# A change to a kernel

A Trainium2 kernel in raw Bass. Each change is traced through the code before it is run; then its result is given, and at the end why.

## The inputs

The reference program's inputs, by name, type and shape:

~~~text
x: float32 [1250, 1024]
src: int32 [20000]
dst: int32 [20000]
L0_gnn_W: float32 [4, 1024, 256]
L0_gnn_a_l: float32 [4, 256]
L0_gnn_a_r: float32 [4, 256]
L0_ffn_rail_maker: float32 [4, 64, 16, 16]
L0_ffn_rail_up_proj: float32 [4, 64, 64, 16]
L0_ffn_w_cproj: float32 [1024, 16384]
L1_gnn_W: float32 [1024, 1024]
L1_gnn_b: float32 [1024]
L1_ffn_w1s: float32 [1024, 256]
L1_ffn_w2s: float32 [1024, 256]
L1_ffn_w3s: float32 [256, 1024]
L1_ffn_W1: float32 [8, 1024, 256]
L1_ffn_W2: float32 [8, 1024, 256]
L1_ffn_W3: float32 [8, 256, 1024]
L1_ffn_Wg: float32 [1024, 8]
~~~

## The kernel

This version passes the check below. Parts that the changes do not touch are left out, as marked.

~~~python
from contextlib import ExitStack
import concourse.bass as bass
from concourse import mybir
F32 = mybir.dt.float32
F32R = mybir.dt.float32r
F16 = mybir.dt.float16
I32 = mybir.dt.int32
U16 = mybir.dt.uint16
ALU = mybir.AluOpType
ACT = mybir.ActivationFunctionType
AX = mybir.AxisListType
NODES = 1250
DIM = 1024
EDGES = 20000
HEADS = 4
P = 125
TILES = NODES // P
# ... lines 18 to 21 left out
HEAD_F = DIM // HEADS
KT = DIM // 128
BANK = 512
# ... lines 25 to 33 left out
SLOPE = 0.2
# ... lines 35 to 39 left out
XN_UP = 256.0
# ... lines 41 to 50 left out
class Core:
# ... lines 52 to 54 left out
    def sb(self, name, shape, dt):
        return self.ctx.enter_context(self.nc.sbuf_tensor(f"{self.stage}_{name}", shape, dt))
    def ps(self, name, shape):
        return self.ctx.enter_context(self.nc.psum_tensor(f"{self.stage}_{name}", shape, F32))
    def sem(self, name):
        semaphore = self.nc.alloc_semaphore(f"{self.stage}_{name}")
        self.spent.append(semaphore)
        return semaphore
# ... lines 63 to 67 left out
    for half in range(2):
# ... lines 69 to 74 left out
def opening(nc, ident, room, counts, ct, cnt, deg, indeg, X_all, x, w, a_l, a_r, z_d, el, er, src, dst, maker, up, combs, scales, spare, eps):
# ... lines 76 to 78 left out
    with ExitStack() as ctx:
# ... lines 80 to 94 left out
        begin, before = c.sb("begin", [TILES, 1], F32), c.sb("before", [TILES, TILES], F32)
        low, low1, high = c.sb("low", [TILES, 1], F32), c.sb("low1", [TILES, 1], F32), c.sb("high", [TILES, 1], F32)
# ... lines 97 to 130 left out
        ps_count = c.ps("ps_count", [P, 3 * BANK])
        ps_t = c.ps("ps_t", [128, 3, BANK])
        ps_z = c.ps("ps_z", [P, 2, BANK])
# ... lines 134 to 158 left out
        with nc.Block() as block:
            @block.sync
            def _(sp):
# ... lines 162 to 171 left out
                for n, row in enumerate((a_l, a_r)):
                    sp.dma_start(rows[:, n, :], row.partition_broadcast(128)).then_inc(rows_in, 16)
# ... lines 174 to 187 left out
            def _(pool):
                nc.gpsimd.memset(ident[:], 0.0).then_inc(ident_zero, 1)
                pool.wait_ge(ident_zero, 1)
                nc.gpsimd.affine_select(out=ident[:], in_=ident[:], compare_op=ALU.not_equal, fill=1.0, base=0,
# ... lines 192 to 219 left out
            def _(dve):
# ... lines 221 to 252 left out
                nc.vector.tensor_scalar(low[:], low1[:], -1.0, float(CHUNKS - 1), ALU.mult, ALU.add).then_inc(step, 1)
                dve.wait_ge(step, 6)
                nc.vector.scalar_tensor_tensor(last[:], low[:], float(GROUP + 1), high[:], ALU.add, ALU.max).then_inc(step, 1)
                dve.wait_ge(step, 7)
                nc.vector.tensor_tensor(span[:], last[:], low[:], ALU.subtract).then_inc(step, 1)
# ... lines 258 to 261 left out
                nc.vector.tensor_copy(bounds[:, 0:1], low[:])
# ... lines 263 to 278 left out
                def spread(n, lo, hi):
                    dve.wait_ge(std_set, n + 1)
                    nc.vector.reciprocal(rstd[:, lo:hi], std[:, lo:hi]).then_inc(rstd_set, 1)
                    dve.wait_ge(rstd_set, n + 1)
# ... lines 283 to 341 left out
                def dots(t, half):
# ... lines 343 to 347 left out
                    for h in (2 * half, 2 * half + 1):
                        f = slice(h * HEAD_F, (h + 1) * HEAD_F)
                        for side_of, to in enumerate((el, er)):
# ... lines 351 to 356 left out
                spread(0, 0, 2)
# ... lines 358 to 368 left out
                spread(1, 2, 3)
                normalise(2)
                for t in range(1, TILES):
# ... lines 372 to 378 left out
                    if t == 1:
                        spread(2, 3, LATE)
                    if t == 4:
                        spread(3, LATE, TILES)
# ... lines 383 to 397 left out
            def _(pe):
                def turn(t):
# ... lines 400 to 404 left out
                    for k in range(KT):
                        mm = nc.tensor.transpose(ps_t[:, k // 4, (k % 4) * 128:(k % 4) * 128 + P], xn[:, k * 128:(k + 1) * 128],
                                                 ident[0:P, 0:P])
# ... lines 408 to 440 left out
                def turn_counts(t):
# ... lines 442 to 444 left out
                    for j in range(TILES):
                        mm = nc.tensor.transpose(ps_t[0:P, j // 4, (j % 4) * P:(j % 4 + 1) * P],
                                                 count_f[:, j * P:(j + 1) * P], ident[0:P, 0:P])
# ... lines 448 to 451 left out
                for a in range(2):
                    mm = nc.tensor.transpose(ps_z[0:HALF_C, 0, a * P:(a + 1) * P], dst_f[:, a * HALF_C:(a + 1) * HALF_C],
                                             ident[0:P, 0:P])
                mm.then_inc(ends_turned, 1)
                pe.wait_ge(ends_set, 1)
                for a in range(4):
                    mm = nc.tensor.transpose(ps_z[0:TILES, 1, a * HALF_C:(a + 1) * HALF_C],
                                             ends_col[:, a:a + 1].broadcast_to((HALF_C, TILES)), ident[0:HALF_C, 0:HALF_C])
# ... lines 460 to 496 left out
            def _(act):
                def root(n, lo, hi):
                    act.wait_ge(stat_set, 2 * n + 2)
                    nc.scalar.activation(std[:, lo:hi], mean_var[:, lo:hi, 1], ACT.Sqrt, bias=eps_down[:],
                                         scale=XN_UP ** -2).then_inc(std_set, 1)
# ... lines 502 to 506 left out
                def w_hi(k):
                    if k >= 2:
                        act.wait_ge(w_lo_set, k - 1)
                    nc.scalar.activation(wz_of[k]["hi"], wz[:, k, :], ACT.Copy, scale=w_up[:, 0:1].bitcast(F32)).then_inc(w_hi_set, 1)
                def x_hi(n):
# ... lines 512 to 514 left out
                    for h in range(2):
                        nc.scalar.copy(xt_of[n % 2]["hi"][:, 4 * h:4 * h + 4, :],
                                       ps_t[:, h, :].rearrange("p (k f) -> p k f", f=128)[:, :, 0:P]).then_inc(xt_hi_set, 1)
                def z_copy(t, half):
# ... lines 519 to 522 left out
                    nc.scalar.activation(z[:, half * BANK:(half + 1) * BANK], ps_z[:, half, :], ACT.Copy,
                                         scale=z_down[0:P, 0:1]).then_inc(z_set, 1)
                def count_turned(t):
                    act.wait_ge(turned, t + 1)
                    for j in range(TILES):
                        cp = nc.scalar.activation(ct[:, j, t * P:(t + 1) * P], ps_t[0:P, j // 4, (j % 4) * P:(j % 4 + 1) * P],
# ... lines 529 to 535 left out
                for b in range(2):
                    up_of = nc.scalar.activation(upb[:, :, b, :], up_c.rearrange("p o (h k) -> p (o h) k", h=HEADS), ACT.Copy,
                                                 scale=side[:, b:b + 1])
                up_of.then_inc(spread_set, 1)
                for r in range(8):
                    mk_of = nc.scalar.activation(mk[:, :, r, :], mk_c.rearrange("p o (h i) -> p (o h) i", h=HEADS), ACT.Copy,
                                                 scale=own[:, r, 0:1])
# ... lines 543 to 545 left out
                for t in range(TILES):
# ... lines 547 to 551 left out
                    if t == 0:
                        for o in range(OCTETS):
                            act.wait_ge(comb_sum, o + 1)
                            nc.scalar.copy(comb[:, o, :], ps_t[:, o % 3, :]).then_inc(comb_set, 1)
# ... lines 556 to 567 left out
                    elif t + 1 < TILES:
# ... lines 569 to 579 left out
                    if t == 1:
                        act.wait_ge(scale_step, 3)
                        nc.scalar.activation(combs["hi"][:].rearrange("p o h f -> p (o h f)"), comb.rearrange("p o f -> p (o f)"),
                                             ACT.Copy, scale=up_scale[:, 0:1].bitcast(F32)).then_inc(hi_set, 1)
def attention(nc, X, ident, ct, cnt, z_d, el, er, deg, dis, stat_parts, spare, mean_var, std, rstd, rstd_up, eps, ps, rows_d):
    HALF_T = TILES // 2
    HALF = HALF_T * P
    ZW = HEAD_F + 1
    DEEP = 4
    TAKE_LAG = 3
    BANKS = 8
    with ExitStack() as ctx:
        c = Core(nc, ctx, "att")
# ... lines 593 to 604 stand in the diff
        total, inv = c.sb("total", [P, BANKS], F32), c.sb("inv", [P, BANKS], F32)
        far = c.sb("far", [P, 1], F32)
        z_in = [c.sem(f"z_in{k}") for k in range(HEADS)]
        edgeless, maxed, cols_set = c.sem("edgeless"), c.sem("maxed"), c.sem("cols_set")
        rows_turned, rows_set, far_set = c.sem("rows_turned"), c.sem("rows_set"), c.sem("far_set")
        ones_set, root_set, dis_set = c.sem("ones_set"), c.sem("root_set"), c.sem("dis_set")
        no_edge = [spare[k][0:P, 0:NODES] for k in range(2)]
        junk = [spare[k][0:P, NODES:NODES + NODES // 2].bitcast(mybir.dt.bfloat16) for k in range(2)]
# ... lines 613 to 635 stand in the diff
            nc.vector.tensor_tensor_reduce(junk[to], row_a[:, h, :], no_edge[m % 2], 1.0, FAR,
# ... lines 637 to 643 stand in the diff
            nc.vector.tensor_tensor(top[at], max_el[at], er[at], ALU.add).then_inc(cols_set, 1)
            dve.wait_ge(cols_set, done + 1)
            nc.vector.scalar_tensor_tensor(peak[at], top[at], SLOPE, top[at], ALU.mult, ALU.max).then_inc(cols_set, 1)
            dve.wait_ge(cols_set, done + 2)
            nc.vector.tensor_tensor(col_a[at], er[at], peak[at], ALU.subtract).then_inc(cols_set, 1)
            nc.vector.scalar_tensor_tensor(col_b[at], er[at], SLOPE, peak[at], ALU.mult, ALU.subtract).then_inc(cols_set, 1)
        with nc.Block() as block:
            @block.sync
            def _(sp):
                for h in range(LAST):
                    rows_to(sp, zh[:, h, :, 0:HEAD_F], z_d.rearrange("(t p) (h f) -> p h t f", p=P, h=HEADS)[:, h], z_in[h])
            @block.gpsimd
            def _(pool):
                nc.gpsimd.memset(zh[:, 0:LAST, :, HEAD_F:ZW], 1.0).then_inc(ones_set, 1)
            @block.vector
# ... lines 659 to 664 stand in the diff
                        dve.wait_ge(maxed, TILES)
                        columns_of(dve, 0, 1, 0)
                dve.wait_ge(maxed, EARLY)
                dve.wait_ge(root_set, 1)
                nc.vector.reciprocal(dis[:], root[:]).then_inc(dis_set, 1)
                dve.wait_ge(dis_set, 1)
            @block.scalar
            def _(act):
                def take_rows(n, row, h):
                    act.wait_ge(rows_turned, n + 1)
                    for a, w in ((0, 4), (4, 4), (8, TILES - 8)):
                        cp = nc.scalar.copy(row[:, h, a * P:(a + w) * P], ps_row[n % 2][0:P, a // 4, 0:w * P])
                    cp.then_inc(rows_set, 1)
                nc.scalar.activation(root[:], deg[:], ACT.Sqrt, bias=1.0).then_inc(root_set, 1)
                act.wait_ge(far_set, 1)
                mask(act, 0)
# ... lines 681 to 692 stand in the diff
                def spread(n, col, h):
                    if n >= 2:
                        pe.wait_ge(rows_set, n - 1)
                    for t in range(TILES):
# ... lines 697 to 707 stand in the diff
        pieces = [[rows_of[0][:, k * HALF:(k + 1) * HALF] for k in range(2)] + [first_cells[:], spare[1][0:P, NODES:NODES + HALF]]
                  + [rows_of[1][:, k * HALF:(k + 1) * HALF] for k in range(2)] + [sums_of[:, k * HALF:(k + 1) * HALF] for k in range(DEEP)],
                  [cells[:, k * HALF:(k + 1) * HALF] for k in range(6 + DEEP)]]
        def low(m):
            return pieces[m >= LOW_SWITCH][m % 2]
        def arg(m):
            return pieces[m >= SWITCH][2 + m % 2]
        def wexp(m):
            return pieces[m >= SWITCH][4 + m % 2]
# ... lines 717 to 722 stand in the diff
        xn_set = c.sem("xn_set")
        ps_o = ps[0:P]
        body = [(h, half, s) for h in range(HEADS) for half in range(2) for s in range(TILES)]
# ... lines 726 to 756 stand in the diff
                    h, half, s = body[m]
                    if h >= 1 and half == 0 and s == 0:
                        dve.wait_ge(rows_in[h], 32)
# ... lines 760 to 765 stand in the diff
                    h, half, s = body[m]
                    if m >= DEEP:
                        dve.wait_ge(used, m - DEEP + 1)
                    dve.wait_ge(exp_set, m + 1)
                    nc.vector.scalar_tensor_tensor(wt(m), wexp(m), 1.0,
                                                   ct[:, s, half * HALF:(half + 1) * HALF], ALU.min, ALU.mult).then_inc(wt_set, 1)
                def take(g):
                    h, half = g // 2, g % 2
                    dve.wait_ge(used, (g + 1) * TILES)
                    a = bank(g, 0)
                    runs = [(a, min(HALF_T, BANKS - a))]
                    if runs[0][1] < HALF_T:
                        runs.append((0, HALF_T - runs[0][1]))
                    for b, w in runs:
                        ins = nc.vector.tensor_scalar(total[:, b:b + w], ps_o[:, b:b + w, HEAD_F], 1e-30, None, ALU.max)
# ... lines 781 to 783 left out
                        ins = nc.vector.reciprocal(inv[:, b:b + w], total[:, b:b + w])
                    ins.then_inc(inv_step, 1)
                    dve.wait_ge(inv_step, 2 * g + 2)
                    for d in range(HALF_T):
                        b = bank(g, d)
                        to = X[:, half * HALF_T + d, h * HEAD_F:(h + 1) * HEAD_F]
                        nc.vector.scalar_tensor_tensor(to, ps_o[:, b, 0:HEAD_F], inv[:, b:b + 1], to,
                                                       ALU.mult, ALU.add).then_inc(taken, 1)
                def pair_stats(g, d):
                    if d == 0:
                        dve.wait_ge(taken, HALF_T * (g + 1))
                    t, i = (g % 2) * HALF_T + d, g // 4
                    nc.vector.bn_stats(stat_parts[:, t, i, :], X[:, t, i * BANK:(i + 1) * BANK]).then_inc(parts_set, 1)
# ... lines 797 to 811 stand in the diff
                    for g in (2, 3, 6):
                        d = m - TAKE_LAG - (g + 1) * TILES - 1
                        if 0 <= d < HALF_T:
                            pair_stats(g, d)
                def layer_of(lo, hi):
                    for t in range(lo, hi):
                        ag = nc.vector.bn_aggr(mean_var[:, t, :], stat_parts[:, t, :, :])
                    ag.then_inc(layer_set, 1)
                dve.wait_ge(parts_set, 3 * HALF_T)
                layer_of(0, HALF_T)
                dve.wait_ge(std_set, 1)
                nc.vector.reciprocal(rstd[:, 0:HALF_T], std[:, 0:HALF_T]).then_inc(rstd_set, 1)
                dve.wait_ge(rstd_set, 1)
                nc.vector.tensor_scalar(rstd_up[:, 0:HALF_T], rstd[:, 0:HALF_T], XN_UP, None, ALU.mult).then_inc(rstd_set, 1)
                dve.wait_ge(rstd_set, 2)
                for t in range(2):
                    nc.vector.tensor_scalar(xn[t], X[:, t, :], mean_var[:, t, 0:1], rstd_up[:, t:t + 1],
                                            ALU.subtract, ALU.mult).then_inc(xn_set, 1)
                dve.wait_ge(xn_set, 2)
            @block.scalar
            def _(act):
                for m in range(STEPS + 1):
                    if m < STEPS:
                        h, half, s = body[m]
                        if h >= 1 and half == 0 and s == 0:
# ... lines 837 to 858 stand in the diff
            def _(pe):
                pe.wait_ge(ones_set, 1)
                for m, (h, half, s) in enumerate(body):
# ... lines 862 to 882 stand in the diff
                            pe.wait_ge(taken, n - BANKS + 1)
                        mm = nc.tensor.matmul(ps_o[:, bank(g, d), 0:ZW], wt(m)[:, d * P:(d + 1) * P],
                                              zh[:, h, s, :], start=(s == 0), stop=(s == TILES - 1))
                    mm.then_inc(used, 1)
def rails(nc, X, mean_var, rstd, rstd_up, ident, combs, scales, cproj, stat_parts, w_land, row, next_scales, w_next, bias, std, eps, rooms, xt_d, ps):
    W = 2 * P
    K4 = HEADS
    OCTETS = RAILS // 8
    HALF_T = TILES // 2
    WN = HALF_T * P
    UNITS = PAIRS // 2
    STAGES = 5
    PIECES = (slice(0, W), slice(W, WN))
# ... lines 896 to 910 left out
    with ExitStack() as ctx:
# ... lines 912 to 932 left out
        inv_step, taken, late_parts = c.sem("inv_step"), c.sem("att_taken"), c.sem("late_parts")
# ... lines 934 to 958 left out
        def turned(t):
            return ps[:, turn_bank(t):turn_bank(t) + 2, 0:4 * P].rearrange("p a (b f) -> p a b f", f=P)
        def by_four(tile):
            return tile.rearrange("p (a b) f -> p a b f", a=2)
        def goal(q, a, b):
            half, cols = ((None, None), (None, None), (1, 1), (None, None), (1, 0), (0, 1), (0, 0))[q]
            if half is None:
                return (acc1, acc7, None, acc6)[q][:, a:b, :]
            return X[:, half * HALF_T + a:half * HALF_T + b, cols * BANK:(cols + 1) * BANK]
        def quarter_of(half, cols):
            return X[:, half * HALF_T:(half + 1) * HALF_T, cols * BANK:(cols + 1) * BANK]
        def over_units(eng, body):
            body(0, 0, 2)
            with eng.Fori(0, END // 2 - 1) as i:
                body(2 * i + 1, 1, 2)
                body(2 * i + 2, 0, 2)
            body(END - 2, 1, 2)
            body(END - 1, 0, 1)
        with nc.Block() as block:
            @block.sync
            def _(sp):
                def w_load(name, u, at=AT):
                    ahead, cols = at[name]
                    row_at = (2 * u + ahead) * 128
                    rows = slice(row_at, row_at + 128)
                    sp.dma_start(b_of[name], cproj.rearrange("(k r) d -> r k d", k=K4)[rows, :, cols * BANK:(cols + 1) * BANK])\
# ... lines 985 to 1022 left out
                sp.dma_start(row[:], bias.partition_broadcast(128)).then_inc(row_in, 16)
                def body(u, left):
# ... lines 1025 to 1048 left out
                for u in range(END):
                    body(u, END - u)
# ... lines 1051 to 1055 left out
            def _(pool):
# ... lines 1057 to 1067 left out
                def body(u, b, left):
# ... lines 1069 to 1071 left out
                over_units(pool, body)
# ... lines 1073 to 1079 left out
            def _(act):
                def x_hi(t):
# ... lines 1082 to 1084 left out
                    nc.scalar.copy(by_four(stage[t % STAGES]["hi"]), turned(t)).then_inc(xt_hi_set, 1)
# ... lines 1086 to 1094 left out
                def gelu(name, j, before, room, junk_of):
# ... lines 1096 to 1101 left out
                    if hi - lo == 2:
                        source = ps[:, 5 + bank:7 + bank, 0:2 * W].rearrange("p a (h f) -> p a h f", h=2)
                        to = raw[name][:, :, lo * P:hi * P].rearrange("p (a h) f -> p a h f", a=2)
                    else:
                        source = ps[:, 5 + bank, 0:HEADS * P].rearrange("p (h f) -> p h f", h=HEADS)
                        to = raw[name][:, :, lo * P:hi * P]
                    nc.scalar.activation(to, source, ACT.Gelu, scale=scales["gelu"][:, 0:1]).then_inc(gelu_set[name], 1)
                def a_hi(u, q, b, piece):
# ... lines 1110 to 1116 left out
                    nc.scalar.activation(hid[(q + b) % 2]["hi"][:, :, PIECES[piece]], raw[SOURCE_A[q]][:, :, PIECES[piece]], ACT.Copy,
                                         scale=scales["hidden"][:, 0:1]).then_inc(a_hi_set, 1)
                def w_hi(u, q, b):
# ... lines 1120 to 1122 left out
                    elif q == 5:
# ... lines 1124 to 1130 left out
                    nc.scalar.activation(w[(q + b) % 2]["hi"], b_of[SOURCE_W[q]], ACT.Copy,
                                         scale=w_scale[:, k:k + 1].bitcast(F32)).then_inc(w_hi_set, 1)
                def end_a_hi(p):
                    n, turn = 7 * END + p, 7 * END + A_TURN[p]
                    for piece in range(2):
# ... lines 1136 to 1138 left out
                        nc.scalar.activation(hid[(p + 1) % 2]["hi"][:, :, PIECES[piece]], raw[END_A[p]][:, :, PIECES[piece]],
                                             ACT.Copy, scale=scales["hidden"][:, 0:1]).then_inc(a_hi_set, 1)
                def end_w_hi(p):
# ... lines 1142 to 1146 left out
                    nc.scalar.activation(w[(p + 1) % 2]["hi"], b_of[END_W[p]], ACT.Copy,
                                         scale=w_scale[:, k:k + 1].bitcast(F32)).then_inc(w_hi_set, 1)
                def next_hi(lo, hi):
                    act.wait_ge(next_scale_set, 1)
                    act.wait_ge(w_lo_set, 7 * END + 6)
                    for k in range(lo, hi):
                        nc.scalar.activation(next_part["hi"][:, k, :], next_land[k], ACT.Copy,
                                             scale=next_scales["w_up"][:, 0:1].bitcast(F32)).then_inc(next_hi_set, 1)
                for t in range(TILES - 1):
                    x_hi(t)
                    if t == 4:
                        act.wait_ge(late_layer, 1)
                        nc.scalar.activation(std[:, HALF_T:TILES], mean_var[:, HALF_T:TILES, 1], ACT.Sqrt, bias=eps[:]).then_inc(late_std, 1)
# ... lines 1160 to 1177 left out
                def body(u, b, left):
                    for q in range(7):
# ... lines 1180 to 1187 left out
                        elif left > 1:
# ... lines 1189 to 1212 left out
                over_units(act, body)
# ... lines 1214 to 1226 left out
                nc.scalar.activation(std[:, HALF_T:TILES], mean_var[:, HALF_T:TILES, 1], ACT.Sqrt, bias=eps[:]).then_inc(std_set, 1)
            @block.vector
            def _(dve):
# ... lines 1230 to 1232 left out
                def attention_out():
                    sums = ps[0:P, 3:8, :]
                    nc.vector.tensor_scalar(total[:], sums[:, :, HEAD_F], 1e-30, None, ALU.max).then_inc(inv_step, 1)
# ... lines 1236 to 1238 left out
                    for d in range(HALF_T):
                        to = X[:, HALF_T + d, (HEADS - 1) * HEAD_F:HEADS * HEAD_F]
                        nc.vector.scalar_tensor_tensor(to, sums[:, d, 0:HEAD_F], inv[:, d:d + 1], to, ALU.mult, ALU.add).then_inc(taken, 1)
                def late_stats():
                    dve.wait_ge(taken, HALF_T)
# ... lines 1244 to 1265 left out
                def scale_of(k, u):
# ... lines 1267 to 1269 left out
                    elif k == 1:
# ... lines 1271 to 1304 left out
                def end_take(p, a, b):
                    half, cols = ((1, 1), (1, 0), (0, 0), (0, 1))[p // 2]
                    k = END_SCALE[p]
                    dve.wait_ge(acc_sum, 5 * (7 * END + p) + b + 10)
                    to = X[:, half * HALF_T + a:half * HALF_T + b, cols * BANK:(cols + 1) * BANK]
                    nc.vector.scalar_tensor_tensor(to, ps[0:P, a:b, :], out_scale[0:P, k:k + 1], to, ALU.mult,
# ... lines 1311 to 1359 left out
                def take(u, q, a, b):
# ... lines 1361 to 1363 left out
                    nc.vector.scalar_tensor_tensor(to, ps[0:P, a:b, :], out_scale[0:P, k:k + 1], to, ALU.mult,
# ... lines 1365 to 1370 left out
                def row_peak():
                    dve.wait_ge(row_in, 16)
                    nc.vector.tensor_reduce(next_peaks[:, KT:KT + 1], row[:], AX.X, ALU.max,
# ... lines 1374 to 1438 left out
                def body(u, b, left):
                    for q in range(7):
# ... lines 1441 to 1443 left out
                        elif left > 1:
# ... lines 1445 to 1451 left out
                        elif q < 6:
                            w_lo(u, q + 1, b)
                        elif left > 1:
# ... lines 1455 to 1483 left out
                over_units(dve, body)
# ... lines 1485 to 1538 left out
            def _(pe):
                pe.sem_inc(acc_sum, 10)
                def turn(t):
                    if t >= 2:
                        pe.wait_ge(xn_set, t - 1)
                    if t == 1:
                        pe.wait_ge(taken, HALF_T)
# ... lines 1546 to 1549 left out
                    for k in range(KT):
                        mm = nc.tensor.transpose(ps[:, turn_bank(t) + k // 4, (k % 4) * P:(k % 4 + 1) * P],
                                                 xn[t % 3][:, k * 128:(k + 1) * 128], ident[0:P, 0:P])
                    mm.then_inc(xt_turned, 1)
                def hidden(name, j, before, turns):
# ... lines 1555 to 1559 left out
                    elif before is not None:
                        pe.wait_ge(gelu_set[before[0]], before[1] + (3, 2)[j])
                    for h in range(HEADS):
                        at = 5 + bank + (h // 2 if hi - lo == 2 else 0)
                        col = (h % 2) * wide if hi - lo == 2 else h * wide
                        mm = nc.tensor.matmul(ps[:, at, col:col + wide], cm[pair][:, h, :],
                                              xs[pair][:, half * WN + lo * P:half * WN + hi * P], start=True, stop=True)
                    mm.then_inc(h_sum, 1)
                def project(u, q, b, t):
# ... lines 1569 to 1576 left out
                    for k in range(K4):
                        for i, (l, r) in enumerate(SPLIT):
                            mm = nc.tensor.matmul(ps[0:P, t, :], hid[(q + b) % 2][l][:, k, t * P:(t + 1) * P],
# ... lines 1580 to 1603 left out
                def body(u, b, left):
# ... lines 1605 to 1624 left out
                def end_project(p, t):
# ... lines 1626 to 1632 left out
                    for k in range(K4):
                        for i, (l, r) in enumerate(SPLIT):
                            mm = nc.tensor.matmul(ps[0:P, t, :], hid[(p + 1) % 2][l][:, k, t * P:(t + 1) * P],
# ... lines 1636 to 1638 left out
                over_units(pe, body)
# ... lines 1640 to 1644 left out
def graph_layer(nc, X, mean_var, rstd, ident, w_land, w_part, row, scales, counts, dis, indeg, combs, stat_parts, std, eps,
# ... lines 1646 to 1650 left out
    HALF_T = TILES // 2
    ORDER = list(range(HALF_T, TILES)) + list(range(HALF_T))
    with ExitStack() as ctx:
# ... lines 1654 to 1695 left out
        ps_x = [c.ps(f"ps_x{k}", [128, 4, 128]) for k in range(2)]
        ps_z = [c.ps(f"ps_z{k}", [P, 2 * BANK]) for k in range(3)]
# ... lines 1698 to 1708 left out
        iotas, ones_set, upper_set, flag_set = c.sem("iotas"), c.sem("ones_set"), c.sem("upper_set"), c.sem("flag_set")
# ... lines 1710 to 1719 left out
        with nc.Block() as block:
# ... lines 1721 to 1753 left out
            def _(pool):
# ... lines 1755 to 1757 left out
                nc.gpsimd.memset(ones[:], 1.0).then_inc(ones_set, 1)
                pool.wait_ge(ones_set, 1)
# ... lines 1760 to 1781 left out
            def _(act):
# ... lines 1783 to 1789 left out
                def part_hi(i):
                    act.wait_ge(part_up_set, i + 1)
                    nc.scalar.activation(high[i % HIGHS][:], land[i % LANDS], ACT.Copy,
                                         scale=part_up[:, i:i + 1].bitcast(F32)).then_inc(part_hi_set, 1)
# ... lines 1794 to 1802 left out
                def own_hi():
# ... lines 1804 to 1807 left out
                    for i, n in enumerate(SHARED):
                        nc.scalar.activation(own[n]["hi"], shared[n], ACT.Copy, scale=own_up[:, i:i + 1].bitcast(F32)).then_inc(own_hi_set, 1)
                def x_hi(t):
# ... lines 1811 to 1813 left out
                    for a in range(2):
                        cp_ = nc.scalar.copy(xt[t % 2]["hi"][:, 4 * a:4 * a + 4, :], ps_x[a][:, :, 0:P])
                    cp_.then_inc(xt_hi_set, 1)
                def count_hi(j):
# ... lines 1818 to 1820 left out
                    nc.scalar.copy(cp[j % RING][:], cnt[j % RING][:]).then_inc(c_hi_set, 1)
                def big_high():
                    act.wait_ge(big_set, 1)
                    nc.scalar.copy(big_hi[:], big[:]).then_inc(big_hi_set, 1)
                def pick_copy(half):
                    act.wait_ge(picked, half + 1)
                    nc.scalar.copy(h_pick[:, half, :], ps_x[half][0:PICKS].rearrange("p a f -> p (a f)")).then_inc(h_pick_set, 1)
                x_hi(0)
                act.wait_ge(late_layer, 1)
                nc.scalar.activation(std[:, 0:HALF_T], mean_var[:, 0:HALF_T, 1], ACT.Sqrt, bias=eps[:]).then_inc(late_std, 1)
                for t in range(TILES):
                    if t + 1 < TILES:
                        x_hi(t + 1)
                    for half in range(2):
                        cols = slice(half * BANK, (half + 1) * BANK)
# ... lines 1836 to 1838 left out
                        nc.scalar.activation(h["hi"][:, ORDER[t], cols], mixed[:, half, :], ACT.Copy,
                                             scale=h_scale[:, ORDER[t]:ORDER[t] + 1]).then_inc(h_hi_set, 1)
# ... lines 1841 to 1854 left out
                nc.scalar.activation(std[:, 0:TILES - 1], mean_var[:, 0:TILES - 1, 1], ACT.Sqrt, bias=eps[:]).then_inc(std_set, 1)
            @block.vector
            def _(dve):
# ... lines 1858 to 1960 left out
                nc.vector.tensor_copy(own_count[:], ident[0:P, 0:P]).then_inc(own_set, 1)
# ... lines 1962 to 1974 left out
                for t in range(TILES):
# ... lines 1976 to 1980 left out
                    for half in range(2):
                        cols = slice(half * BANK, (half + 1) * BANK)
# ... lines 1983 to 1986 left out
                        nc.vector.scalar_tensor_tensor(mixed[:, half, :], ps_z[t % 3][:, cols], scales["w_down"][0:P, 0:1], row[0:P, cols],
                                                       ALU.mult, ALU.add).then_inc(mixed_set, 1)
                        dve.wait_ge(h_hi_set, 2 * t + half + 1)
                        nc.vector.scalar_tensor_tensor(h["lo"][:, at, cols], mixed[:, half, :], h_scale[:, at:at + 1],
                                                       h["hi"][:, at, cols], ALU.mult, ALU.subtract).then_inc(h_lo_set, 1)
# ... lines 1992 to 2002 left out
                for j in range(TILES):
# ... lines 2004 to 2006 left out
                    for half in range(2):
                        cols = slice(half * BANK, (half + 1) * BANK)
                        part_scales(2 * (TILES + j) + half)
                        dve.wait_ge(summed, 2 * j + half + 1)
                        nc.vector.scalar_tensor_tensor(X[:, j, cols], ps_z[(TILES + j) % 3][:, cols], out_scale[:, j:j + 1],
                                                       X[:, j, cols], ALU.mult, ALU.add).then_inc(added, 1)
# ... lines 2013 to 2035 left out
            def _(pe):
                def turn(t):
# ... lines 2038 to 2040 left out
                    for k in range(KT):
                        mm = nc.tensor.transpose(ps_x[k // 4][:, k % 4, 0:P], xn[t % 2][:, k * 128:(k + 1) * 128],
                                                 ident[0:P, 0:P])
                    mm.then_inc(turned, 1)
                turn(0)
                for t in range(TILES):
# ... lines 2047 to 2049 left out
                    for half in range(2):
                        cols = slice(half * BANK, (half + 1) * BANK)
# ... lines 2052 to 2071 left out
                def aggregate(j, half):
                    n_z, cols = TILES + j, slice(half * BANK, (half + 1) * BANK)
# ... lines 2074 to 2108 left out
def experts(nc, X_all, mean_var, rstd, std, eps, stat_parts, ident, own_w1g, own_w2, own_w3, up_room, w3_room, own_scales, split_two, split_d, W3, xn_d, out):
# ... lines 2110 to 2115 left out
    with ExitStack() as ctx:
# ... lines 2117 to 2173 left out
        low, high = c.sb("low", [P, TILES], F32), c.sb("high", [P, TILES], F32)
# ... lines 2175 to 2199 left out
        with nc.Block() as block:
# ... lines 2201 to 2292 left out
            def _(act):
                def x_copy(u):
                    n = P if u < TILES else SLOT
                    for h in range(2):
# ... lines 2297 to 2300 left out
                        nc.scalar.activation(to[:, 4 * h:4 * h + 4, :], ps_t[h][:, :, 0:n], ACT.Copy, scale=XN_UP).then_inc(xt_set, 1)
                def gelu(u):
# ... lines 2303 to 2306 left out
                    if u < TILES:
                        nc.scalar.activation(gelu_f[u % 2][0:P, :], ps_a[u % 2][0:P, 0:INTER], ACT.Gelu,
                                             scale=own_scales["gelu"][0:P, 0:1]).then_inc(gelu_set, 1)
                    else:
                        s = u - TILES
                        act.wait_ge(scales_set, 1 if s < EXPERTS else 2)
                        nc.scalar.activation(gelu_f[u % 2][:], ps_a[u % 2][:, 0:INTER], ACT.Gelu,
                                             scale=slot_scale["gelu"][:, s:s + 1]).then_inc(gelu_set, 1)
                def g_copy(u):
                    act.wait_ge(g_turned, u + 1)
                    if u < TILES:
                        nc.scalar.copy(own_gt["hi"][:, u], ps_g[u % 2][:, :, 0:P]).then_inc(gt_set, 1)
                    else:
                        if u >= TILES + 2:
                            act.wait_ge(y_sum, 2 * (u - 2) + 2)
                        nc.scalar.copy(gt[u % 2][:], ps_g[u % 2]).then_inc(gt_set, 1)
# ... lines 2323 to 2327 left out
                nc.scalar.activation(std[:, TILES - 1:TILES], mean_var[:, TILES - 1:TILES, 1], ACT.Sqrt, bias=eps[:]).then_inc(last_std, 1)
# ... lines 2329 to 2349 left out
            def _(dve):
# ... lines 2351 to 2387 left out
                def own_out(t):
                    for h in range(2):
                        cols = slice(h * BANK, (h + 1) * BANK)
# ... lines 2391 to 2393 left out
                def slot_out(s):
# ... lines 2395 to 2397 left out
                    for h in range(2):
                        cols = slice(h * BANK, (h + 1) * BANK)
                        dve.wait_ge(y_sum, 2 * u + h + 1)
                        nc.vector.tensor_copy(res[s % 2][:, cols], ps_y[:, h, :]).then_inc(y_taken, 1)
# ... lines 2402 to 2627 left out
def program(nc, out, x, src, dst, W0, a_l, a_r, maker, up, cproj, W1g, b1g, w1s, w2s, w3s, W1, W2, W3, Wg):
# ... lines 2629 to 2634 left out
    rows_d = scratch("rows_d", (2 * HEADS * TILES, P))
    split_d = scratch("split_d", (EXPERTS, 128, 4 * PART), F16)
    xt_d = scratch("xt_d", (2, 128, TILES, RAILS // 8 * P), F16)
    with ExitStack() as ctx:
# ... lines 2639 to 2641 left out
        ident = keep.sb("ident", [128, 128], F32)
        mean_var, rstd = keep.sb("mean_var", [P, TILES, 2], F32), keep.sb("rstd", [P, TILES], F32)
        el, er = keep.sb("el", [P, TILES, HEADS], F32), keep.sb("er", [P, TILES, HEADS], F32)
# ... lines 2645 to 2667 left out
        with ExitStack() as counting:
            c = Core(nc, counting, "counts")
            room = c.sb("room", [128, 2 * TILES * NODES], U16)
            ct, cnt = [room[0:P, k * TILES * NODES:(k + 1) * TILES * NODES].rearrange("p (t d) -> p t d", t=TILES) for k in range(2)]
            opening(nc, ident, room, counts, ct, cnt, deg, indeg, X_all, x, W0, a_l, a_r, z_d, el, er, src, dst, maker, up, combs, scales, spare, eps)
            wide = ctx.enter_context(ExitStack())
            ps = Core(nc, wide, "wide").ps("ps", [128, 8, BANK])
# ... lines 2675 to 2680 left out
        row = c.sb("row", [128, DIM], F32)
# ... lines 2682 to 2718 left out
~~~

## The check

Each version is built for the chip and then run in the instruction-level simulator with its race detector on. The run must end, and the outputs must be finite and agree with the reference within bounds. A version can fail by a data race, a semaphore race, a deadlock, NaN or inf, wrong values, a read of memory that it has not written, or a refusal by the build. The simulator fills memory that was never written with NaN and refuses most reads of bytes that still belong to an earlier tile. The race detector takes semaphore waits and drains, with what follows from them, as order. Queue order serves between TensorE's matmuls and transposes, except in the row-tile case below; on another engine it does not order a compute instruction's write after an earlier compute instruction's read, whatever the distance. It also counts as data races, when nothing orders them, two engines on one PSUM bank and 32-partition quadrant, reads included; two matmuls from different row tiles of one tiling mode into one bank and quadrant; and two Pool instructions in which different Q7 cores both read or both write the same 16 partitions, the cores being counted from each operand's start partition. A wait on an engine's compute instruction covers its earlier compute instructions. Most reads of SBUF or PSUM bytes last written under another tensor's name are refused, padding included.

## Change 1, to the kernel above

~~~diff
--- before.py
+++ after.py
@@ -593,12 +593,12 @@
         row_a, row_b = c.sb("row_a", [P, HEADS, NODES], F32), c.sb("row_b", [P, HEADS, NODES], F32)
         zh = c.sb("zh", [P, HEADS, TILES, ZW], F32)
         max_el, top, peak = [c.sb(n, [P, TILES, HEADS], F32) for n in ("max_el", "top", "peak")]
-        el_low = c.sb("el_low", [P, TILES, HEADS], F32)
+        el_low, el_under, el_low_under = [c.sb(n, [P, TILES, HEADS], F32) for n in ("el_low", "el_under", "el_low_under")]
         cols = c.sb("cols", [P, HEADS, 2, TILES], F32)
         col_a, col_b = [cols[:, :, k].rearrange("p h t -> p t h") for k in range(2)]
-        lines, last_lines = c.sb("lines", [2 * (HEADS - 2) * TILES, P], F32), c.sb("last_lines", [2 * TILES, P], F32)
-        lines_turned, lines_set, lines_out = c.sem("lines_turned"), c.sem("lines_set"), c.sem("lines_out")
-        last_turned, last_set, last_out = c.sem("last_turned"), c.sem("last_set"), c.sem("last_out")
+        lines = [c.sb(f"lines{h}", [2 * TILES, P], F32) for h in range(1, HEADS)]
+        lines_turned, lines_set = [c.sem(f"lines_turned{h}") for h in range(1, HEADS)], [c.sem(f"lines_set{h}") for h in range(1, HEADS)]
+        lines_out = [c.sem(f"lines_out{h}") for h in range(1, HEADS)]
         warm, first_cells = c.sb("warm", [P, 1], F32), c.sb("first_cells", [P, HALF], F32)
         rows_in = [c.sem(f"rows_in{h}") for h in range(HEADS)]
         root = c.sb("root", [P, TILES], F32)
@@ -613,23 +613,17 @@
         ps_row = [ps[:, 3 * k:3 * k + 3, :] for k in range(2)]
         LAST = HEADS - 1
         SWITCH, LOW_SWITCH = 5 * TILES, 3 * TILES
-        LATE_MAX = {2 + 9 * t // 2: t for t in range(TILES)}
-        LATE_COLS, LATE_LINES = SWITCH - 6, SWITCH - 4
-        ps_line, ps_last = ps[0:2 * (HEADS - 2) * TILES, 6, :], ps[0:2 * TILES, 2, :]
-        maxima = [(t, t, 0) for t in range(TILES)] + [(TILES + t, t, h) for t in range(TILES) for h in range(1, LAST)]
-        maxima += [(2 * TILES + t, t, LAST) for t in range(TILES)]
-        EARLY = LAST * TILES
-        FIRST_COLS = TILES + 6
-        def used_masks(j):
-            if j < TILES:
-                return j + 1
-            if j < 2 * TILES:
-                return TILES + (HEADS - 2) * (j - TILES + 1)
-            return EARLY + j - 2 * TILES + 1
+        LATE_MAX = {3 + 11 * t // 5: t for t in range(TILES)}
+        LATE_MAX.update({26 + 2 * t: TILES + t for t in range(TILES)})
+        COLS_AT, LINES_AT, LINES_BY = {2: 1, 24: 2, 46: 3}, {3: 1, 26: 2, 48: 3}, {TILES: 1, 3 * TILES: 2, SWITCH: 3}
+        ps_line = [ps[0:2 * TILES, bank_of, :] for bank_of in (6, 1, 2)]
+        maxima = [(h * TILES + t, t, h) for h in range(HEADS) for t in range(TILES)]
+        EARLY = 2 * TILES
+        FIRST_COLS = TILES + 1
         def maximum(dve, n):
             m, t, h = maxima[n]
             dve.wait_ge(edgeless, m + 1)
-            dve.wait_ge(rows_set, h + 1)
+            dve.wait_ge(rows_set, (1, 2, 5, 6)[h])
             to = n % 2 if n < EARLY else 0
             if n >= 2:
                 dve.wait_ge(maxed, n - 1 if n < EARLY else n)
@@ -637,7 +631,7 @@
                                            ALU.subtract, ALU.max, max_el[:, t, h:h + 1]).then_inc(maxed, 1)
         def mask(act, m):
             if m >= 2:
-                act.wait_ge(maxed, used_masks(m - 2))
+                act.wait_ge(maxed, m - 1)
             nc.scalar.activation(no_edge[m % 2], cnt[:, m % TILES, :], ACT.Relu, bias=far[:], scale=FAR).then_inc(edgeless, 1)
         def columns_of(dve, lo, hi, done):
             at = (slice(None), slice(None), slice(lo, hi))
@@ -659,6 +653,8 @@
             def _(dve):
                 nc.vector.memset(far[:], -FAR).then_inc(far_set, 1)
                 nc.vector.tensor_scalar(el_low[:], el[:], SLOPE, None, ALU.mult)
+                nc.vector.tensor_scalar(el_under[:], el[:], -1.0, None, ALU.mult)
+                nc.vector.tensor_scalar(el_low_under[:], el[:], -SLOPE, None, ALU.mult)
                 for n in range(EARLY):
                     maximum(dve, n)
                     if n == FIRST_COLS:
@@ -681,12 +677,14 @@
                 take_rows(0, row_a, 0)
                 for m in range(1, 2 * TILES):
                     mask(act, m)
-                    if m in (7, 9, 10):
-                        take_rows({7: 1, 9: 2, 10: 3}[m], row_a, {7: 1, 9: 2, 10: 3}[m])
-                    if m == TILES + 4:
-                        take_rows(HEADS, row_a, 0)
-                    if m == TILES + 6:
-                        take_rows(HEADS + 1, row_b, 0)
+                    if m == TILES - 1:
+                        take_rows(1, row_a, 1)
+                    if m == TILES + 1:
+                        take_rows(2, row_a, 0)
+                    if m == TILES + 2:
+                        take_rows(3, row_b, 0)
+                for h in range(2, HEADS):
+                    take_rows(h + 2, row_a, h)
                 nc.scalar.activation(warm[:], far[:], ACT.Exp, scale=-1.0)
             @block.tensor
             def _(pe):
@@ -697,11 +695,13 @@
                         mm = nc.tensor.transpose(ps_row[n % 2][:, t // 4, (t % 4) * P:(t % 4 + 1) * P],
                                                  col[:, t, h:h + 1].broadcast_to((P, 128)), ident[0:P, 0:P])
                     mm.then_inc(rows_turned, 1)
-                for h in range(HEADS):
+                for h in range(2):
                     spread(h, el, h)
                 pe.wait_ge(cols_set, 4)
-                spread(HEADS, col_a, 0)
-                spread(HEADS + 1, col_b, 0)
+                spread(2, col_a, 0)
+                spread(3, col_b, 0)
+                for h in range(2, HEADS):
+                    spread(h + 2, el, h)
         cells = cnt[:].rearrange("p t d -> p (t d)").bitcast(F32)
         rows_of = [row_b[:, h, :] for h in (LAST - 1, LAST)]
         sums_of = zh[:, LAST].rearrange("p t f -> p (t f)")
@@ -717,6 +717,7 @@
         def wt(m):
             return pieces[m >= SWITCH][6 + m % DEEP]
         low_set, arg_set, exp_set, wt_set = c.sem("low_set"), c.sem("arg_set"), c.sem("exp_set"), c.sem("wt_set")
+        wt_pooled, cells_set = c.sem("wt_pooled"), c.sem("cells_set")
         used, taken, inv_step = c.sem("wt_used"), c.sem("att_taken"), c.sem("inv_step")
         parts_set, layer_set, std_set, rstd_set = c.sem("parts_set"), c.sem("layer_set"), c.sem("std_set"), c.sem("rstd_set")
         xn = [spare[1][0:P, k * DIM:(k + 1) * DIM] for k in range(2)]
@@ -726,31 +727,43 @@
         STEPS = len(body)
         def bank(g, d):
             return (g * HALF_T + d) % BANKS
+        def pooled(m):
+            return m % DEEP == 2
+        def pooled_by(n):
+            return (n + 1) // DEEP
+        def weighed_by(n):
+            return n - pooled_by(n)
         with nc.Block() as block:
             @block.sync
             def _(sp):
-                sp.wait_ge(lines_set, 1)
-                sp.dma_start(rows_d[2 * TILES:2 * LAST * TILES], lines[:]).then_inc(lines_out, 16)
-                sp.wait_ge(lines_out, 16)
                 by_row = rows_d.rearrange("(h k t) p -> h k (t p)", h=HEADS, k=2)
                 def rows_back(h):
+                    sp.wait_ge(lines_set[h - 1], 1)
+                    sp.dma_start(rows_d[2 * h * TILES:2 * (h + 1) * TILES], lines[h - 1][:]).then_inc(lines_out[h - 1], 16)
+                    sp.wait_ge(lines_out[h - 1], 16)
                     sp.dma_start(row_a[:, h, :], by_row[h, 0].partition_broadcast(P)).then_inc(rows_in[h], 16)
                     if h == LAST - 1:
                         sp.wait_ge(arg_set, LOW_SWITCH)
                     if h == LAST:
                         sp.wait_ge(used, SWITCH)
                     sp.dma_start(row_b[:, h, :], by_row[h, 1].partition_broadcast(P)).then_inc(rows_in[h], 16)
-                for h in range(1, LAST):
+                for h in range(1, HEADS):
                     rows_back(h)
-                sp.wait_ge(last_set, 1)
-                sp.dma_start(rows_d[2 * LAST * TILES:2 * HEADS * TILES], last_lines[:]).then_inc(last_out, 16)
-                sp.wait_ge(last_out, 16)
-                rows_back(LAST)
                 rows_to(sp, zh[:, LAST, :, 0:HEAD_F], z_d.rearrange("(t p) (h f) -> p h t f", p=P, h=HEADS)[:, LAST], z_in[LAST])
             @block.gpsimd
             def _(pool):
-                pool.wait_ge(used, SWITCH)
-                nc.gpsimd.memset(zh[:, LAST, :, HEAD_F:ZW], 1.0).then_inc(ones_set, 1)
+                for m in range(STEPS):
+                    if m == SWITCH + 1:
+                        pool.wait_ge(used, SWITCH)
+                        nc.gpsimd.memset(zh[:, LAST, :, HEAD_F:ZW], 1.0).then_inc(ones_set, 1)
+                    if pooled(m):
+                        h, half, s = body[m]
+                        if m >= DEEP:
+                            pool.wait_ge(used, m - DEEP + 1)
+                        nc.gpsimd.tensor_copy(wt(m), ct[:, s, half * HALF:(half + 1) * HALF]).then_inc(cells_set, 1)
+                        pool.wait_ge(cells_set, pooled_by(m + 1))
+                        pool.wait_ge(exp_set, m + 1)
+                        nc.gpsimd.tensor_tensor(wt(m), wexp(m), wt(m), ALU.mult).then_inc(wt_pooled, 1)
             @block.vector
             def _(dve):
                 def argument(m):
@@ -760,6 +773,10 @@
                     dve.wait_ge(low_set, m + 1)
                     if m >= 2:
                         dve.wait_ge(exp_set, m - 1)
+                    if pooled(m):
+                        dve.wait_ge(wt_set, weighed_by(m - 1))
+                        nc.vector.tensor_tensor(wexp(m), arg(m), low(m), ALU.min).then_inc(arg_set, 1)
+                        return
                     nc.vector.scalar_tensor_tensor(arg(m), row_a[:, h, half * HALF:(half + 1) * HALF],
                                                    el[:, s, h:h + 1], low(m), ALU.add, ALU.max).then_inc(arg_set, 1)
                 def weigh(m):
@@ -797,15 +814,14 @@
                 for m in range(STEPS + 1):
                     if m < STEPS:
                         argument(m)
-                    if m >= 1:
+                    if m >= 1 and not pooled(m - 1):
                         weigh(m - 1)
-                    if m == 2:
-                        columns_of(dve, 1, LAST, 4)
+                    if m in COLS_AT:
+                        h = COLS_AT[m]
+                        dve.wait_ge(maxed, (h + 1) * TILES)
+                        columns_of(dve, h, h + 1, 4 * h)
                     if m in LATE_MAX:
                         maximum(dve, EARLY + LATE_MAX[m])
-                    if m == LATE_COLS:
-                        dve.wait_ge(maxed, HEADS * TILES)
-                        columns_of(dve, LAST, HEADS, 8)
                     if m > TILES and (m - TAKE_LAG) % TILES == 0:
                         g = (m - TAKE_LAG) // TILES - 1
                         take(g)
@@ -837,22 +853,30 @@
                             act.wait_ge(rows_in[h], 32)
                         if m >= 2:
                             act.wait_ge(arg_set, m - 1)
-                        nc.scalar.activation(low(m), row_b[:, h, half * HALF:(half + 1) * HALF], ACT.Identity,
-                                             bias=el_low[:, s, h:h + 1]).then_inc(low_set, 1)
+                        of_a, of_b = [row[:, h, half * HALF:(half + 1) * HALF] for row in (row_a, row_b)]
+                        if pooled(m):
+                            act.wait_ge(exp_set, m - 1)
+                            nc.scalar.activation(arg(m), of_a, ACT.Relu, bias=el_under[:, s, h:h + 1], scale=-1.0)
+                            nc.scalar.activation(low(m), of_b, ACT.Relu, bias=el_low_under[:, s, h:h + 1], scale=-1.0).then_inc(low_set, 1)
+                        else:
+                            nc.scalar.activation(low(m), of_b, ACT.Identity, bias=el_low[:, s, h:h + 1]).then_inc(low_set, 1)
                     if m >= 1:
                         k = m - 1
                         act.wait_ge(arg_set, k + 1)
-                        if k >= 2:
-                            act.wait_ge(wt_set, k - 1)
-                        nc.scalar.activation(wexp(k), arg(k), ACT.Exp).then_inc(exp_set, 1)
+                        if pooled(k):
+                            nc.scalar.activation(wexp(k), wexp(k), ACT.Exp, scale=-1.0).then_inc(exp_set, 1)
+                        else:
+                            if k >= 2 and pooled(k - 2):
+                                act.wait_ge(wt_pooled, pooled_by(k - 1))
+                            elif k >= 2:
+                                act.wait_ge(wt_set, weighed_by(k - 1))
+                            nc.scalar.activation(wexp(k), arg(k), ACT.Exp).then_inc(exp_set, 1)
                     if m + 1 in LATE_MAX:
-                        mask(act, 2 * TILES + LATE_MAX[m + 1])
-                    if m == LATE_LINES + 1:
-                        act.wait_ge(last_turned, 1)
-                        nc.scalar.copy(last_lines[:], ps_last[:, 0:P]).then_inc(last_set, 1)
-                    if m == 6:
-                        act.wait_ge(lines_turned, 1)
-                        nc.scalar.copy(lines[:], ps_line[:, 0:P]).then_inc(lines_set, 1)
+                        mask(act, EARLY + LATE_MAX[m + 1])
+                    if m - 1 in LINES_AT:
+                        h = LINES_AT[m - 1]
+                        act.wait_ge(lines_turned[h - 1], 1)
+                        nc.scalar.copy(lines[h - 1][:], ps_line[h - 1][:, 0:P]).then_inc(lines_set[h - 1], 1)
                 act.wait_ge(layer_set, 1)
                 nc.scalar.activation(std[:, 0:HALF_T], mean_var[:, 0:HALF_T, 1], ACT.Sqrt, bias=eps[:]).then_inc(std_set, 1)
             @block.tensor
@@ -862,21 +886,21 @@
                     g = m // TILES
                     if half == 0 and s == 0:
                         pe.wait_ge(z_in[h], 32)
-                    if m == 3:
-                        pe.wait_ge(cols_set, 8)
-                        nc.tensor.transpose(ps_line[:, 0:P], cols[:, 1:LAST].rearrange("p h k t -> p (h k t)"),
-                                            ident[0:P, 0:P]).then_inc(lines_turned, 1)
-                    if m == LATE_LINES:
-                        pe.wait_ge(cols_set, 12)
-                        pe.wait_ge(taken, 4 * HALF_T)
-                        nc.tensor.transpose(ps_last[:, 0:P], cols[:, LAST].rearrange("p k t -> p (k t)"), ident[0:P, 0:P]).then_inc(last_turned, 1)
-                    if m == SWITCH:
-                        pe.wait_ge(last_set, 1)
+                    if m in LINES_AT:
+                        h = LINES_AT[m]
+                        pe.wait_ge(cols_set, 4 * (h + 1))
+                        if h >= 2:
+                            pe.wait_ge(taken, (2 * HALF_T, 4 * HALF_T)[h - 2])
+                        nc.tensor.transpose(ps_line[h - 1][:, 0:P], cols[:, h].rearrange("p k t -> p (k t)"),
+                                            ident[0:P, 0:P]).then_inc(lines_turned[h - 1], 1)
+                    if m in LINES_BY:
+                        pe.wait_ge(lines_set[LINES_BY[m] - 1], 1)
                     if m == LAST * 2 * TILES:
                         pe.wait_ge(ones_set, 2)
-                    if m == TILES:
-                        pe.wait_ge(lines_set, 1)
-                    pe.wait_ge(wt_set, m + 1)
+                    if pooled(m):
+                        pe.wait_ge(wt_pooled, pooled_by(m + 1))
+                    else:
+                        pe.wait_ge(wt_set, weighed_by(m + 1))
                     for d in range(HALF_T):
                         n = g * HALF_T + d
                         if s == 0 and n >= BANKS:
~~~

### Trace

1. Hunks in order.
 - Allocations: adds `el_under`, `el_low_under`; three `lines` tiles [20, 125] with per-head semaphores replace `lines` and `last_lines`.
 - Maxima: head-major, `EARLY` = 20, `FIRST_COLS` = 11, new `LATE_MAX`, `COLS_AT`, `LINES_AT`, `LINES_BY`; `ps_line` in banks 6, 1, 2; `rows_set` thresholds (1, 2, 5, 6).
 - `mask` waits `maxed` m-1.
 - Block one: two more DVE scalings; row takes moved; PE spreads reordered.
 - Block two: semaphores `wt_pooled`, `cells_set`; every m with m % 4 == 2 is weighed on Pool.
 - Sync runs `rows_back(1..3)`; ACT gains a Relu pair; PE waits and line transposes change.

2. Can block one stall? ACT takes rows 0 first, 1 after mask 9, 2 after mask 11, 3 after mask 12, then 4 and 5. `mask(11)` waits `maxed` 10. DVE runs `maximum(11)`, then `columns_of(0, 1, 0)`, raising `cols_set` to 4. PE then runs `spread(2, col_a, 0)`, and take 2 proceeds. Mask 11 precedes that take, so there is no cycle. `spread(4)` needs `rows_set` 3 and `spread(5)` needs 4; both are met by takes 2 and 3. The thresholds match: head 2 is take 4 (`rows_set` 5), head 3 is take 5 (6).

3. Is row_a[:, 0] overwritten early by take 2? It follows `rows_turned` 3, which follows `cols_set` 4, issued after `dve.wait_ge(maxed, TILES)`. All ten head-0 maxima are done.

4. Masks: maximum n uses mask n exactly once, so `maxed` >= m-1 means maximum m-2 has finished and no_edge[m % 2] is free. Late junk is always `junk[0]`, leaving the spare[1] half for arg slot 1. No clash.

5. Late schedule. Head-2 maxima run at DVE steps 3, 5, 7, 9, 11, 14, 16, 18, 20, 22; head-3 at 26, 28, ..., 44. Columns at 2, 24 and 46 wait for `maxed` 20, 30 and 40, all issued earlier. `cols_set` goes 4 to 8, 12, 16, equal to PE's `4 * (h + 1)`. Mask 22 at ACT trip 6 needs maximum 20 at DVE step 3; mask 39 at trip 43 needs maximum 38 at step 42... step 42 is t = 8, n = 38, but the wait is `maxed` >= 38, which is maximum 37 at step 40. No cycle.

6. Do the cell buffers trample `cnt`? `low` moves to cnt[:, 0] and cnt[:, 1] at m = 30. Masks 30 and 31 read those at ACT trips 25 and 27. Low(30) waits `arg_set` 29; DVE ran maximum 30 at step 26, after its `edgeless` wait, before argument(28). Low(31) waits `arg_set` 30, argument(29), after the step-28 maximum. So the writes follow the reads through semaphores. From m = 50 cnt[:, 2..9] is used; the last mask is consumed at step 44. Pool's wt(50) is cnt[:, 8], read by the mask for step 42. Pool waits `used` 47, and PE's earlier wait for weigh(45) follows that DVE maximum. Ordered.

7. Counting functions: pooled steps are 2, 6, ..., 78. `pooled_by(3)` = 1, `pooled_by(51)` = 13, `pooled_by(79)` = 20. `weighed_by(1)` = 1, `weighed_by(4)` = 3. PE waits the right counter for each m, and `arg_set`, `low_set`, `exp_set` still rise once per m.

8. Pooled arithmetic: arg = relu(-(a+el)), low = relu(-(b+0.2el)). Their minimum is relu(-max of the two), and exp(-that) is min(1, exp(max)). Multiplying by `ct` equals the old `ALU.min, ALU.mult` result.

9. Trip m = 2. ACT waits `exp_set` 1, so exp(0) has read arg slot 0; `arg_set` 1 covers DVE's write there and its low(0) read. The Relu without an increment is covered by the following `low_set`. DVE waits `low_set` 3 and `wt_set` 1, so weigh(0) has read wexp slot 0, then writes the minimum. ACT exponentiates in place after `arg_set` 3. Pool copies `ct` into wt(2), waits `cells_set` 1 and `exp_set` 3, multiplies.
   Next user exp(4): k-2 = 2 is pooled, and it waits `wt_pooled` >= `pooled_by(3)` = 1. arg(4) waits `exp_set` 3, which follows the minimum. Odd steps use the other slots and wait `wt_set`: exp(5) waits `weighed_by(4)` = 3, covering weigh(3).

10. Trip m = 6: Pool waits `used` 3, so matmul 2 has read wt slot 2. min(6) waits `wt_set` `weighed_by(5)` = 4, including weigh(4), which followed exp(4) and Pool's multiply. Trip 78 repeats this with `used` 75; no weigh(78) is issued and weigh(79) falls in the last trip.

11. Pool legality: all operands are SBUF, partitions 0 to 124, same start, so core k touches its own 16 partitions throughout. The Trainium skill's GPSIMD reference says consecutive Pool instructions are no barrier between cores; here the copy and multiply are separated by the `cells_set` wait. The ones memset at m = 51 waits `used` 50, so wt slots in zh[:, LAST] are spent; its column is disjoint from the z DMA, which also follows `used` 50. PE needs `ones_set` 2 only at 60.

12. PSUM lines. Groups use g0 0-4, g1 5,6,7,0,1, g2 2-6, g3 7,0,1,2,3, g4 4-7,0, g5 1-5.
   - Head 1, m = 3, bank 6: first needed at m = 10, which waits `lines_set[0]`.
   - Head 2, m = 26, bank 1: last used by g1, and `taken` 10 covers it; g3 at m = 30 waits.
   - Head 3, m = 48, bank 2: last used by g3, `taken` 20; g5 at 50 waits.
   The skill's PSUM page makes bank × quadrant the unit of collision; ACT's copies have each bank alone.

13. Could those waits lock up? ACT trip 4 waits for PE's m = 3 transpose, needing matmul 2, exp(2) from trip 3, and columns at DVE step 2. ACT trip 27 needs PE at 26, hence weigh(25) in DVE step 26, needing low(26) from trip 26. Trip 49 is alike; take(3) at step 43 precedes it. All point backward.

14. Sync: row_a[:, h] is overwritten only after the lines of h, hence after its maxima. row_b[:, 2] waits `arg_set` 30 (old low slots), row_b[:, 3] waits `used` 50 (old wexp slots, Pool's reads included, since PE waited on them). ACT now reads row_a too, behind `rows_in[h]` 32. The row order (k t) matches `by_row`.

15. New biases `el_under` and `el_low_under` are written by DVE in block one before its later `maxed` and `dis_set` waits, and read by ACT in the next block. Growth is about 820 bytes per partition and five semaphores net; totals are in left-out lines and cannot be formed.

16. Weighing: every slot reuse found is closed by a wait. The riskiest new access is the shared wexp slot between DVE's minimum, ACT's in-place exp and Pool's multiply, closed by `act.wait_ge(wt_pooled, pooled_by(k - 1))` and `dve.wait_ge(wt_set, weighed_by(m - 1))`. The forecast is a pass, with unseen space limits the remaining doubt.

Verdict before the run: it passes the check (chance of passing: 85 in 100).

### Result

The version failed with a data race.

~~~text
RaceCondition: Single-core race (core 0)
READ(att_zh) without proper synchronization with prior op WRITE(att_zh) that updates att_z_in1 to 16, but this READ only waited on att_z_in1 >= 0. The prior op is SDMA packets on HWDGE queue of SP (qSPDynamicHW) engines 0,1,2,3,4,5,6,7,8,9,10,11,12,13,14,15 (#76 on engine 0).
Prior Instruction I-3997 :  SP DMACopy out=[dt.float32@att_zh_set+2570:[[10280, 112], [257, 10], [1, 256]]] in=[dt.float32@z_d_set+256:[[1024, 112], [128000, 10], [1, 256]]] queue=qSPDynamicHW mode=Copy oob_is_err=True cce_op=AluOpType.bypass single_packet=False ant_dge_precooked=True  update:S[att_z_in1]+=16
Current Instruction I-5519 :  PE Matmult wait:S[att_wt_set]>=3 out=[dt.float32@wide_ps_set:[[4096, 125], [1, 257]]] in=[dt.float32@att_zh_set+3341:[[10280, 125], [1, 257]], dt.float32@att_zh_set+9585:[[10280, 125], [1, 125]]] start_tensor_calc=False stop_tensor_calc=False tile_size=(128, 128) tile_position=(0, 0) 
~~~

## Trying a fix

The PE matmul waits `att_wt_set` >= 3, which is `weighed_by(4)`, so m = 3, where `body[3]` has h = 0. It reads `att_zh` at 3341 = 2570 + 3 * 257, which is `zh[:, 1, 3]`; the other operand, 9585 = 7710 + 3 * 625, is `wt(3)`. The pending write at 2570 is the `z_in1` load of head 1, which PE awaits only at m = 20. The change set this off with `h = LINES_AT[m]`: it overwrites the loop's `h` before the matmul reads `zh[:, h, s, :]`. The same assignment makes m = 26 read head 2 for 1, and m = 48 head 3 for 2. The line head needs its own name; waiting for `z_in[1]` would leave wrong values. The DVE and ACT reuses of `h` are harmless: DVE's helpers have their own, and ACT sets it again before its next use.

~~~diff
--- before.py
+++ after.py
@@ -888,10 +888,10 @@
                         pe.wait_ge(z_in[h], 32)
                     if m in LINES_AT:
-                        h = LINES_AT[m]
-                        pe.wait_ge(cols_set, 4 * (h + 1))
-                        if h >= 2:
-                            pe.wait_ge(taken, (2 * HALF_T, 4 * HALF_T)[h - 2])
-                        nc.tensor.transpose(ps_line[h - 1][:, 0:P], cols[:, h].rearrange("p k t -> p (k t)"),
-                                            ident[0:P, 0:P]).then_inc(lines_turned[h - 1], 1)
+                        head = LINES_AT[m]
+                        pe.wait_ge(cols_set, 4 * (head + 1))
+                        if head >= 2:
+                            pe.wait_ge(taken, (2 * HALF_T, 4 * HALF_T)[head - 2])
+                        nc.tensor.transpose(ps_line[head - 1][:, 0:P], cols[:, head].rearrange("p k t -> p (k t)"),
+                                            ident[0:P, 0:P]).then_inc(lines_turned[head - 1], 1)
                     if m in LINES_BY:
                         pe.wait_ge(lines_set[LINES_BY[m] - 1], 1)
~~~

With `head` for the line transpose, the matmuls at m = 3, 26 and 48 read heads 0, 1 and 2 again, each behind its own `z_in` wait. No wait, count or allocation changes. The run stopped at m = 3, so later faults could still be hidden: the DVE, ACT and Pool sharing of `wexp`, the reuse of `cnt` and the lines in banks 1 and 2. Recounted, their waits hold, so a pass is likely. Chance of passing: 88 in 100.

The patched version passed the check.

The pass confirms that the PE loop's `h` was the fault and bears out the waits at m = 26 and 48, the pooled weighing and the line banks under this check, though the patched version was not run on a chip. The patch cures the fault: it adds no wait and gives up no overlap and no part of the change. No other printed place needs mending.

## Why change 1 failed

The check's rule decides the case: a read of what another engine's DMA wrote needs a wait that covers the write before it. Before the change, nothing between the PE loop's header and the matmul assigned `h`. So `pe.wait_ge(z_in[h], 32)`, taken on a head's first step, covered every later read of `zh[:, h, s, :]` for that head.

A chip would be harmed too: even with the data landed, the weights of head 0 would multiply z of head 1, and at m = 48 the region of head 3 still holds weight slots; not run.

The trace in hindsight. Step 12 visited the hunk, followed only banks, `taken` and `lines_set`, and closed it. Step 13 followed the same trips for lock-up. Neither carried `h` past the block to the matmul. It was assumed without a check that `h = LINES_AT[m]` stayed local to the line transpose.

Following trip m = 3 to its last line would have shown it: the wait on `z_in[h]` is skipped because s is 3, and the matmul then takes whatever `h` holds.

Step 7 checked the waits before the matmul, and step 16 spoke only of the slot reuses it had found; neither looked at the matmul's operands, so the pass verdict does not stand for the failing version. The counts recomputed from steps 5, 6, 12 and 15 (late maxima, banks, about 820 bytes, five semaphores) agree with the code, and the patched version passed with them unchanged.

To carry over. When a change inserts an assignment inside a loop body, check whether the name is already in use there, as a loop variable or otherwise, and follow it to every use before it is set again, matmul operands included.
